# A change to a kernel

A Trainium2 kernel in Tile for eight cores. Each change is traced through the code before it is run; then its result is given, and at the end why.

## The inputs

From the reference program:

~~~python
kernel_name = 'mk_decoder_preln_d1_seqx_r8_ae37d6'
~~~

The reference program's inputs, by name, type and shape, before any split over the cores:

~~~text
x: bfloat16 [32, 64, 512]
ctx_4096: bfloat16 [32, 64, 512]
L0_attn_qkv_w: bfloat16 [12288, 512]
L0_attn_out_w: bfloat16 [512, 4096]
L0_attn_gate_w: bfloat16 [4096, 512]
L0_attn_norm_w: bfloat16 [4096]
L0_xattn_Wq: bfloat16 [64, 64]
L0_xattn_bq: bfloat16 [64]
L0_xattn_Wk: bfloat16 [64, 64]
L0_xattn_bk: bfloat16 [64]
L0_xattn_Wv: bfloat16 [64, 64]
L0_xattn_bv: bfloat16 [64]
L0_ffn_identity: bfloat16 [512, 512]
~~~

## The kernel

This version passes the check below.

~~~python
from contextlib import ExitStack
import ml_dtypes
import numpy as np
import concourse.bass as bass
import concourse.tile as tile
from concourse import mybir
BF = mybir.dt.bfloat16
F32 = mybir.dt.float32
ALU = mybir.AluOpType
ACT = mybir.ActivationFunctionType
AX = mybir.AxisListType
GROUPS = [list(range(8))]
ALL = ("core_a", "core_b", "hbm")
NJ = 4
NH = 4
def input_shard_spec():
    return {
        "L0_attn_qkv_w": (ALL, None),
        "L0_attn_gate_w": (ALL, None),
        "L0_attn_out_w": (None, ALL),
        "L0_attn_norm_w": (ALL,),
    }
def _constants():
    heads, layer, n_layers = 32, 1, 32
    base = 1.0 / 2.0 ** (8.0 / heads)
    factor = 1.0 - layer / (n_layers - 1 + 1e-5) + 1e-5
    slope = base ** (np.arange(heads) + 1.0) * factor
    p = np.arange(128)
    same = (p[:, None] // 64) == (p[None, :] // 64)
    diff = p[None, :] - p[:, None]
    keep = same & (diff >= 0)
    mask = np.where(keep[None], np.exp(-slope[:, None, None] * np.maximum(diff, 0)[None]), 0.0)
    mask = mask.reshape(8, NH, 128, 128).transpose(0, 2, 1, 3).reshape(8, 128, NH * 128)
    ident = np.eye(128)
    sel = np.zeros((128, 4, 128))
    for t in range(4):
        for c in range(16):
            sel[c::16, t, 4 * c + t] = 1.0
    twice = np.zeros((128, 128))
    twice[:64] = np.concatenate([np.eye(64), np.eye(64)], axis=1)
    common = np.concatenate([ident, sel.reshape(128, 512), twice], axis=1)
    return mask.astype(ml_dtypes.bfloat16), common.astype(ml_dtypes.bfloat16)
def kernel(tc, ins, outs):
    nc = tc.nc
    mask_np, common_np = _constants()
    mask_d = nc.inline_tensor(mask_np, name="decay_mask")
    common_d = nc.inline_tensor(common_np, name="ident_sel")
    x, ctx = ins["x"], ins["ctx_4096"]
    qkvw, gw, ow = ins["L0_attn_qkv_w"], ins["L0_attn_gate_w"], ins["L0_attn_out_w"]
    with ExitStack() as es:
        P = es.enter_context(tc.sbuf_pool(name="const", bufs=1))
        W = es.enter_context(tc.sbuf_pool(name="work", bufs=3))
        S = es.enter_context(tc.sbuf_pool(name="small", bufs=4))
        PS = es.enter_context(tc.psum_pool(name="psum", bufs=2))
        es.enter_context(nc.allow_non_contiguous_dma(reason="small parameter vectors"))
        ET = mybir.EngineType
        es.enter_context(tc.manual_schedule(engines={ET.PE, ET.Activation, ET.DVE, ET.SP}))
        common = P.tile([128, 768], BF, name="common")
        ident = common[:, 0:128]
        sel = common[:, 128:640].rearrange("p (t c) -> p t c", t=4)
        twice = common[:, 640:768]
        ctxs = P.tile([128, 4, 512], BF, name="ctxs")
        wqk = P.tile([128, 3, 128], BF, name="wqk")
        bqk = P.tile([128, 3], BF, name="bqk")
        uf = P.tile([128, 1], F32, name="uf")
        bvf = P.tile([128, 1], F32, name="bvf")
        xs = [P.tile([128, 4, 512], BF, name=f"xs{j}") for j in range(NJ)]
        xT = [P.tile([128, 4, 4, 128], BF, name=f"xT{j}") for j in range(NJ)]
        wqkT = P.tile([128, 4, 4, 256], BF, name="wqkT")
        wvT = P.tile([128, 4, 512], BF, name="wvT")
        gT = P.tile([128, 4, 512], BF, name="gT")
        oT = P.tile([128, 4, 512], BF, name="oT")
        iT = P.tile([128, 4, 512], BF, name="iT")
        nw = P.tile([128, 4], BF, name="nw")
        nwf = P.tile([128, 4], F32, name="nwf")
        mask = P.tile([128, 4, 128], BF, name="mask")
        xres = P.tile([128, 3, 512], BF, name="xres")
        ones = P.tile([128, 128], BF, name="ones")
        avg = P.tile([128, 128], BF, name="avg")
        mhalf = P.tile([128, 4], F32, name="mhalf")
        amat = P.tile([128, 128], BF, name="amat")
        wvp = P.tile([128, 128], BF, name="wvp")
        wvD = P.tile([128, 128], BF, name="wvD")
        PT = [P.tile([128, 4, 4, 128], BF, name=f"PT{j}") for j in range(NJ)]
        recv01 = P.tile([128, 514], BF, name="recv01")
        recv2 = P.tile([128, 514], BF, name="recv2")
        recv3 = P.tile([128, 2056], BF, name="recv3")
        gath01 = P.tile([128, 8, 512], BF, name="gath01")
        gath2 = P.tile([64, 8, 512], BF, name="gath2")
        gath3 = [P.tile([64, 8, 256], BF, name=f"gath3{h}") for h in range(2)]
        res01 = P.tile([128, 512], BF, name="res01")
        res2 = P.tile([128, 512], BF, name="res2")
        res3 = [P.tile([128, 256], BF, name=f"res3{h}") for h in range(2)]
        part = {}
        scr = P.tile([128, 1], F32, name="scr")
        warm = P.tile([128, 512], BF, name="warm")
        xv = x.rearrange("(j t h) c f -> j (h c) t f", j=4, t=4, h=2)
        nc.sync.dma_start(out=xs[0][:, 0], in_=xv[0][:, 0])
        nc.scalar.dma_start(out=xs[0][:, 1], in_=xv[0][:, 1])
        nc.gpsimd.dma_start(out=common[:, 0:128], in_=common_d[:, 0:128])
        nc.scalar.dma_start(out=xs[0][:, 2:4], in_=xv[0][:, 2:4])
        nc.vector.memset(warm[:], 0.0)
        nc.vector.memset(wqk[:], 0.0)
        nc.vector.memset(bqk[:], 0.0)
        nc.vector.memset(mhalf[:], -0.5)
        nc.vector.memset(ones[:], 1.0)
        nc.vector.memset(avg[:], 1.0 / 512.0)
        nc.vector.memset(wvD[:], 0.0)
        nc.vector.memset(ctxs[64:128], 0.0)
        nc.scalar.activation(out=nwf[:, 0:1], in_=mhalf[:, 0:1], func=ACT.Silu)
        for i in range(NH):
            nc.sync.dma_start_transpose(out=wvT[:, :, i * 128:(i + 1) * 128],
                                        in_=qkvw[i * 384 + 256:i * 384 + 384, :])
        for i in range(NH):
            nc.sync.dma_start_transpose(out=wqkT[:, :, i, :], in_=qkvw[i * 384:i * 384 + 256, :])
        nc.gpsimd.dma_start(out=mask[:], in_=mask_d[bass.ds(nc.gpsimd.partition_id(), 1), :, :].rearrange("o p (i n) -> (o p) i n", i=4))
        pid = nc.sync.partition_id()
        nc.sync.dma_start(out=xs[1][:], in_=xv[1])
        nc.sync.dma_start(out=ctxs[0:64], in_=ctx.rearrange("(j r) c f -> r c j f", j=4)[bass.ds(pid, 1)].rearrange("o c j f -> (o c) j f"))
        for k, n in enumerate(("L0_xattn_Wq", "L0_xattn_Wk", "L0_xattn_Wv")):
            nc.sync.dma_start(out=wqk[0:64, k, 0:64], in_=ins[n][:, :])
        for k, n in ((0, "L0_xattn_bq"), (2, "L0_xattn_bv")):
            nc.sync.dma_start(out=bqk[0:64, k:k + 1], in_=ins[n].rearrange("(p o) -> p o", o=1))
        nc.sync.dma_start_transpose(out=gT[:], in_=gw[:, :])
        nc.sync.dma_start(out=common[:, 128:768], in_=common_d[:, 128:768])
        nc.sync.dma_start(out=xs[2][:], in_=xv[2])
        nc.sync.dma_start(out=nw[:], in_=ins["L0_attn_norm_w"].rearrange("(i p) -> p i", p=128))
        nc.sync.dma_start(out=xs[3][:], in_=xv[3])
        nc.sync.dma_start_transpose(out=oT[:], in_=ow[:, :])
        def late_loads():
            nc.sync.dma_start_transpose(out=iT[:], in_=ins["L0_ffn_identity"][:, :])
            xrv = x.rearrange("(j r) c f -> r c j f", j=4)[bass.ds(pid, 1)].rearrange("o c j f -> (o c) j f")
            nc.sync.dma_start(out=xres[64:128, 0, :], in_=xrv[:, 1])
            nc.sync.dma_start(out=xres[0:64, 0, :], in_=xrv[:, 0])
            nc.sync.dma_start(out=xres[0:64, 1:3, :], in_=xrv[:, 2:4])
            for k in range(1, 3):
                nc.sync.dma_start(out=xres[64:128, k, :], in_=warm[64:128, :])
            nc.sync.dma_start(out=recv2[64:128, 0:512], in_=warm[64:128, :])
            nc.vector.memset(recv2[64:128, 512:514], 0.0)
        def warm_up(n, tag="mm", bufs=4):
            ps = PS.tile([128, 512], F32, name="pw", tag=tag, bufs=bufs)
            for k in range(n):
                nc.tensor.matmul(ps[:], lhsT=warm[:, 0:128], rhs=warm[:], start=k == 0, stop=k == n - 1)
        def rstd_of(var_ap, n, p, eps, scale, tag):
            t = S.tile([p, n], F32, name=f"ve_{tag}", tag=f"ve_{tag}")
            nc.vector.tensor_scalar(out=t[:], in0=var_ap, scalar1=scale, scalar2=eps, op0=ALU.mult, op1=ALU.add)
            r = S.tile([p, n], F32, name=f"rs_{tag}", tag=f"rs_{tag}")
            nc.gpsimd.tensor_tensor(out=r[:], in0=t[:], in1=mhalf[0:p, 0:n], op=ALU.pow)
            return r
        lnr = {}
        lst = {}
        def ln_stat(j, t):
            if t == 0:
                lst[j] = S.tile([128, 4, 6], F32, name="st4", bufs=2)
            nc.vector.bn_stats(out=lst[j][:, t, :], in_=xs[j][:, t, :])
            if t == 3:
                mv = S.tile([128, 4, 2], F32, name="mv4")
                for u in range(4):
                    nc.vector.bn_aggr(out=mv[:, u, :], in_=lst[j][:, u, :])
                r = rstd_of(mv[:, :, 1], 4, 128, 1e-5, 1.0, "x4")
                for u in range(4):
                    lnr[j, u] = (mv[:, u, 0:1], r[:, u:u + 1])
        def ln_stats(j, t0, n):
            mv = S.tile([128, n, 2], F32, name="mv", tag=f"mv{n}")
            st = S.tile([128, n, 6], F32, name="st", tag=f"st{n}")
            for t in range(n):
                nc.vector.bn_stats(out=st[:, t, :], in_=xs[j][:, t0 + t, :])
            for t in range(n):
                nc.vector.bn_aggr(out=mv[:, t, :], in_=st[:, t, :])
            r = rstd_of(mv[:, :, 1], n, 128, 1e-5, 1.0, f"x{n}")
            for t in range(n):
                lnr[j, t0 + t] = (mv[:, t, 0:1], r[:, t:t + 1])
        def ln_apply(j, t, dst):
            m, r = lnr[j, t]
            (nc.gpsimd if j > 1 else nc.vector).tensor_scalar(out=dst, in0=xs[j][:, t, :], scalar1=m, scalar2=r, op0=ALU.subtract, op1=ALU.mult)
        def ln_head(t):
            xn = W.tile([128, 512], BF, name="xn", bufs=2)
            ln_apply(0, t, xn[:])
            ps = PS.tile([128, 4, 128], BF, name="pxT", tag="sa", bufs=2)
            for k in range(4):
                nc.tensor.transpose(ps[:, k, :], xn[:, k * 128:(k + 1) * 128], ident)
            nc.scalar.copy(out=xT[0][:, t], in_=ps[:])
        xn4 = {}
        def ln_rows(j, t):
            if t == 0:
                xn4[j] = W.tile([128, 4, 512], BF, name="xn4", bufs=2)
            ln_apply(j, t, xn4[j][:, t, :])
            if t == 3:
                nc.sync.dma_start_transpose(out=xT[j][:].rearrange("p t k n -> p (t k) n"),
                                            in_=xn4[j][:].rearrange("p t f -> p (t f)"))
        def xattn_setup():
            tp = PS.tile([128, 258], F32, name="tp", tag="p2", bufs=2)
            nc.tensor.matmul(tp[:, 0:128], lhsT=wqk[:, 0, :], rhs=wqk[:, 1, :], start=True, stop=True)
            nc.tensor.matmul(tp[:, 128:256], lhsT=wqk[:, 2, :], rhs=ident, start=True, stop=True)
            nc.tensor.matmul(tp[:, 256:257], lhsT=wqk[:, 1, :], rhs=bqk[:, 0:1], start=True, stop=True)
            nc.vector.tensor_copy(out=amat[:], in_=tp[:, 0:128])
            nc.vector.tensor_copy(out=wvp[:], in_=tp[:, 128:256])
            nc.vector.tensor_copy(out=uf[:], in_=tp[:, 256:257])
        def xattn_setup2():
            tp = PS.tile([128, 132], F32, name="tp2", tag="p2", bufs=2)
            nc.tensor.matmul(tp[:, 0:64], lhsT=twice, rhs=wvp[:, 0:64], start=True, stop=True)
            nc.tensor.matmul(tp[:, 64:65], lhsT=twice, rhs=bqk[:, 2:3], start=True, stop=True)
            for h in range(2):
                nc.vector.tensor_copy(out=wvD[h * 64:(h + 1) * 64, h * 64:(h + 1) * 64], in_=tp[h * 64:(h + 1) * 64, 0:64])
            nc.vector.tensor_copy(out=bvf[:], in_=tp[:, 64:65])
        qk, prob = {}, {}
        def xattn_qk(j):
            q = W.tile([128, 512], BF, name="xq", bufs=3)
            ps = PS.tile([128, 512], F32, name="pqk", tag="p2", bufs=2)
            nc.tensor.matmul(ps[:], lhsT=amat[:], rhs=ctxs[:, j, :], start=True, stop=True)
            nc.vector.tensor_scalar(out=q[:], in0=ps[:], scalar1=uf[:], scalar2=None, op0=ALU.add)
            qk[j] = q
        def xattn_r(j, t):
            q = qk[j]
            if t == 0:
                prob[j] = (W.tile([128, 4, 512], BF, name="prob", tag="prob", bufs=2),
                           S.tile([128, 4], F32, name="psums"), S.tile([128, 4], F32, name="nmax"))
            pr, sm, nm = prob[j]
            ps = PS.tile([128, 512], F32, name="pR", tag="p2", bufs=2)
            nc.tensor.matmul(ps[:], lhsT=q[:, t * 128:(t + 1) * 128], rhs=ctxs[:, j, :], start=True, stop=True)
            nc.vector.tensor_reduce(out=nm[:, t:t + 1], in_=ps[:], axis=AX.X, op=ALU.max, negate=True)
            nc.scalar.activation(out=pr[:, t, :], in_=ps[:], func=ACT.Exp, bias=nm[:, t:t + 1], accum_out=sm[:, t:t + 1])
        def xattn_scale(j):
            pr, sm, nm = prob[j]
            rc = S.tile([128, 4], F32, name="prec")
            nc.vector.reciprocal(out=rc[:], in_=sm[:])
            for t in range(4):
                nc.vector.tensor_scalar(out=pr[:, t, :], in0=pr[:, t, :], scalar1=rc[:, t:t + 1], scalar2=None, op0=ALU.mult)
            if j < 2:
                nc.sync.dma_start_transpose(out=PT[j][:].rearrange("p t k n -> p (t k) n"),
                                            in_=pr[:].rearrange("p t f -> p (t f)"))
        def prob_transpose(j, t):
            ps = PS.tile([128, 4, 128], BF, name="pPT", tag="p2", bufs=2)
            for k in range(4):
                nc.tensor.transpose(ps[:, k, :], prob[j][0][:, t, k * 128:(k + 1) * 128], ident)
            nc.vector.tensor_copy(out=PT[j][:, t], in_=ps[:])
        qT, kT, gS, vS, GT, SQ, ST = {}, {}, {}, {}, {}, {}, {}
        def proj(j, lhs, func, scale, tag):
            ps = PS.tile([128, 512], F32, name="pj", tag="mm", bufs=4)
            for kk in range(4):
                nc.tensor.matmul(ps[:], lhsT=lhs[:, kk, :], rhs=xT[j][:, :, kk, :], start=kk == 0, stop=kk == 3)
            o = W.tile([128, 512], BF, name=f"o{tag}", tag=f"o{tag}", bufs=4 if tag == "g" else 3)
            nc.scalar.activation(out=o[:], in_=ps[:], func=func, scale=scale)
            return o
        def unit_qk(j, i):
            qT[j, i] = proj(j, wqkT[:, :, i, 0:128], ACT.Silu, 1.0, "q")
            kT[j, i] = proj(j, wqkT[:, :, i, 128:256], ACT.Silu, 1.0, "k")
        def unit_g(j, i):
            gS[j, i] = proj(j, gT[:, :, i * 128:(i + 1) * 128], ACT.Tanh, 0.5, "g")
        psV = {}
        def v_half(j, t, h):
            if h == 0:
                psV[j, t] = PS.tile([128, 512], F32, name="pv", tag="mm", bufs=4)
            sl = slice(h * 256, (h + 1) * 256)
            for kk in range(4):
                nc.tensor.matmul(psV[j, t][:, sl], lhsT=xT[j][:, t, kk, :], rhs=wvT[:, kk, sl], start=kk == 0, stop=kk == 3)
            if h == 1:
                v_done(j, t)
        def unit_v(j, t):
            psV[j, t] = PS.tile([128, 512], F32, name="pv", tag="mm", bufs=4)
            for kk in range(4):
                nc.tensor.matmul(psV[j, t][:], lhsT=xT[j][:, t, kk, :], rhs=wvT[:, kk, :], start=kk == 0, stop=kk == 3)
            v_done(j, t)
        def v_done(j, t):
            ps = psV[j, t]
            o = W.tile([128, 512], BF, name="ov", bufs=7)
            nc.scalar.activation(out=o[:], in_=ps[:], func=ACT.Silu)
            vS[j, t] = o
        def unit_s(j, i):
            ps = PS.tile([128, 4, 128], F32, name="pS", tag="sa")
            for t in range(4):
                sl = slice(t * 128, (t + 1) * 128)
                nc.tensor.matmul(ps[:, t, :], lhsT=kT[j, i][:, sl], rhs=qT[j, i][:, sl], start=True, stop=True)
            o = W.tile([128, 4, 128], BF, name="oS", bufs=4)
            nc.vector.tensor_tensor(out=o[:], in0=ps[:], in1=mask[:, i:i + 1, :].to_broadcast([128, 4, 128]), op=ALU.mult)
            ST[j, i] = o
        def unit_t(j, i, tag="sa"):
            ps = PS.tile([128, 512], F32, name="pA", tag=tag, bufs=2)
            for t in range(4):
                nc.tensor.matmul(ps[:, t * 128:(t + 1) * 128], lhsT=vS[j, t][:, i * 128:(i + 1) * 128],
                                 rhs=ST[j, i][:, t, :], start=True, stop=True)
            g = W.tile([128, 512], BF, name="GT", bufs=6)
            sq = W.tile([128, 512], BF, name="SQ", bufs=4)
            nc.vector.scalar_tensor_tensor(out=g[:], in0=gS[j, i][:], scalar=1.0, in1=ps[:], op0=ALU.add, op1=ALU.mult)
            nc.scalar.activation(out=sq[:], in_=ps[:], func=ACT.Square)
            GT[j, i], SQ[j, i] = g, sq
        psO = {}
        def unit_o(j, t, heads=range(NH)):
            if 0 in heads:
                psO[j, t] = PS.tile([128, 512], F32, name="pO", tag="mm", bufs=4)
            ps = psO[j, t]
            for i in heads:
                nc.tensor.matmul(ps[:], lhsT=GT[j, i][:].rearrange("p (n t) -> p t n", t=4)[:, t, :], rhs=oT[:, i, :],
                                 start=i == 0, stop=i == NH - 1)
            if NH - 1 in heads:
                dst = part[j][:, t, 0:512] if j < 3 else part[j][:, t * 512:(t + 1) * 512]
                if j in (1, 2) or t % 2:
                    nc.scalar.copy(out=dst, in_=ps[:])
                else:
                    nc.vector.tensor_copy(out=dst, in_=ps[:])
        def unit_ohead(j, i):
            for t in range(4):
                unit_o(j, t, (i,))
        def unit_ss(j):
            if j < 3:
                nc.vector.memset(part[j][:, :, 513:514], 0.0)
            ps = PS.tile([128, 4, 2], F32, name="pSS", tag="sa")
            for t in range(4):
                for i in range(NH):
                    nc.tensor.matmul(ps[:, t, 0:1], lhsT=SQ[j, i][:].rearrange("p (n t) -> p t n", t=4)[:, t, :], rhs=ones[:, 0:1],
                                     start=i == 0, stop=i == NH - 1)
            dst = part[j][:, :, 512:513] if j < 3 else part[j][:, 2048:2056].rearrange("p (t w) -> p t w", w=2)[:, :, 0:1]
            nc.vector.tensor_copy(out=dst, in_=ps[:, :, 0:1])
        cc = [None]
        def reduce_to(j, dst):
            with tc.collective(replica_groups=GROUPS, shared_outs=[dst], shared_ins=[part[j][:]], sems=1) as c:
                inc = c.remote_dma_broadcast_einops(dst, part[j][:], remote_sem=c.sems[0],
                                                    reduce="R (S c) t f -> S (c t) f", op=ALU.add)
                c.wait_inc(c.sems[0], inc, acquire=[dst], acquire_for_writing=[part[j][:]])
        def open_last():
            cc[0] = es.enter_context(tc.collective(
                replica_groups=GROUPS, shared_outs=[t[:] for t in (recv3, gath2, *gath3)], sems=5))
        def exchange():
            c = cc[0]
            for sem, sl in ((c.sems[0], slice(0, 1024)), (c.sems[4], slice(1024, 2056))):
                inc = c.remote_dma_broadcast_einops(recv3[:, sl], part[3][:, sl], remote_sem=sem,
                                                    rearrange="R (S c) f -> S (R c) f")
                c.wait_inc(sem, inc, acquire=[recv3[:, sl]])
        def gather(c, sem, dst, src):
            inc = c.remote_dma_broadcast_einops(dst, src, remote_sem=sem, repeat="R p f -> S p R f")
            c.wait_inc(sem, inc, acquire=[dst])
        ov = outs[0].rearrange("(j r) c f -> j c r f", j=NJ)
        def store(eng, j, src, sl=slice(0, 512)):
            eng.dma_start(out=ov[j][:, :, sl], in_=src)
        class Rows:
            pass
        def stats(src, n, tag):
            st = S.tile([n, 6], F32, name=f"st_{tag}", tag=f"st_{tag}")
            mv = S.tile([n, 2], F32, name=f"mv_{tag}", tag=f"mv_{tag}")
            nc.vector.bn_stats(out=st[:], in_=src)
            nc.vector.bn_aggr(out=mv[:], in_=st[:])
            return mv, rstd_of(mv[:, 1:2], 1, n, 1e-5, 1.0, tag)
        def transposed(src, n, tag):
            ps = PS.tile([128, 4, n], BF, name="psT", tag="p2", bufs=2)
            for t in range(4):
                nc.tensor.transpose(ps[:, t, :], src[:, t * 128:(t + 1) * 128], ident[0:n, 0:n])
            o = W.tile([128, 4, n], BF, name=tag, tag=f"{tag}{n}", bufs=1)
            nc.scalar.copy(out=o[:], in_=ps[:])
            return o
        def p2_x1(b):
            n = b.n
            rs = rstd_of(b.recv[:, 512:513], 1, n, 1e-5, 1.0 / 4096.0, f"s{n}")
            b.x1 = W.tile([n, 512], BF, name="x1", tag=f"x1{n}", bufs=1)
            nc.vector.scalar_tensor_tensor(out=b.x1[:], in0=b.recv[:, 0:512], scalar=rs[:], in1=b.xres, op0=ALU.mult, op1=ALU.add)
        def p2_tr1(b):
            b.x1T = transposed(b.x1, b.n, "x1T")
            b.mv1, b.r1 = stats(b.x1[:], b.n, f"y{b.n}")
        def p2_attn(b):
            ps = PS.tile([b.n, 512], F32, name="psX", tag="p2", bufs=2)
            w = 128 // len(b.js)
            for t in range(4):
                for h, j in enumerate(b.js):
                    nc.tensor.matmul(ps[h * w:(h + 1) * w, :], lhsT=b.x1T[:, t, h * w:(h + 1) * w],
                                     rhs=PT[j][:, :, t, :], start=t == 0, stop=t == 3)
            b.yn = W.tile([b.n, 512], BF, name="yn", tag=f"yn{b.n}", bufs=1)
            nc.vector.tensor_scalar(out=b.yn[:], in0=ps[:], scalar1=b.mv1[:, 0:1], scalar2=b.r1[:], op0=ALU.subtract, op1=ALU.mult)
        def p2_o(b):
            n = b.n
            ps = PS.tile([n, 512], F32, name="psV", tag="p2", bufs=2)
            nc.tensor.matmul(ps[:], lhsT=wvD[0:n, 0:n], rhs=b.yn[:], start=True, stop=True)
            b.x2 = W.tile([n, 512], BF, name="x2", tag=f"x2{n}", bufs=1)
            nc.vector.scalar_tensor_tensor(out=b.x2[:], in0=ps[:], scalar=bvf[0:n, :], in1=b.x1[:], op0=ALU.add, op1=ALU.add)
        def p2_tr2(b):
            b.x2T = transposed(b.x2, b.n, "x2T")
            b.mv2, b.r2 = stats(b.x2[:], b.n, f"z{b.n}")
        def p2_ffn(b):
            ps = PS.tile([b.n, 512], F32, name="psF", tag="p2", bufs=2)
            for t in range(4):
                nc.tensor.matmul(ps[:], lhsT=b.x2T[:, t, :], rhs=iT[:, t, :], start=t == 0, stop=t == 3)
            nc.vector.scalar_tensor_tensor(out=b.res[:], in0=ps[:], scalar=b.r2[:], in1=b.x2[:], op0=ALU.mult, op1=ALU.add)
        def p2_out01(b):
            with tc.collective(replica_groups=GROUPS, shared_outs=[gath01[:]], sems=1) as c:
                gather(c, c.sems[0], gath01[:], b.res[:])
            for h in range(2):
                store(nc.sync, h, gath01[h * 64:(h + 1) * 64])
        def p2_out2(b):
            gather(cc[0], cc[0].sems[1], gath2[:], b.res[0:64, :])
            store(nc.sync, 2, gath2[:])
        b01, b2 = Rows(), Rows()
        b01.n, b01.js, b01.recv, b01.xres, b01.res = 128, (0, 1), recv01, xres[:, 0, :], res01
        b2.n, b2.js, b2.recv, b2.xres, b2.res = 128, (2,), recv2, xres[:, 1, :], res2
        def tail():
            HS = (slice(0, 256), slice(256, 512))
            ps = [PS.tile([128, 256], F32, name="psY", tag="mm", bufs=4) for _ in range(2)]
            def add(t, h):
                nc.tensor.matmul(ps[h][:], lhsT=sel[:, t, :], rhs=recv3[:, t * 512 + h * 256:t * 512 + h * 256 + 256],
                                 start=t == 0, stop=t == 3)
            for t in range(2):
                for h in range(2):
                    add(t, h)
            psS = PS.tile([128, 2], F32, name="psS", tag="sa", bufs=2)
            for t in range(4):
                nc.tensor.matmul(psS[:], lhsT=sel[:, t, :], rhs=recv3[:, 2048 + 2 * t:2050 + 2 * t], start=t == 0, stop=t == 3)
            for h in range(2):
                for t in range(2, 4):
                    add(t, h)
            rs = rstd_of(psS[:, 0:1], 1, 128, 1e-5, 1.0 / 4096.0, "s128")
            x1 = W.tile([128, 512], BF, name="x1", tag="x1t", bufs=1)
            x1b = W.tile([128, 512], BF, name="x1b", bufs=1)
            x1T = W.tile([128, 4, 128], BF, name="x1T", tag="x1Tt", bufs=1)
            st = S.tile([128, 2, 6], F32, name="st1t")
            mv1 = S.tile([128, 2], F32, name="mv_y128", tag="mv_y128")
            for h in range(2):
                nc.vector.scalar_tensor_tensor(out=x1[:, HS[h]], in0=ps[h][:], scalar=rs[:], in1=xres[:, 2, HS[h]],
                                               op0=ALU.mult, op1=ALU.add)
            warm_up(3)
            for h in range(2):
                psx = PS.tile([128, 2, 128], BF, name="psT", tag="p2", bufs=2)
                for t in range(2):
                    lo = (2 * h + t) * 128
                    nc.tensor.transpose(psx[:, t, :], x1[:, lo:lo + 128], ident)
                nc.scalar.copy(out=x1T[:, 2 * h:2 * h + 2], in_=psx[:])
            for h in range(2):
                nc.vector.bn_stats(out=st[:, h, :], in_=x1[:, HS[h]])
            nc.vector.bn_aggr(out=mv1[:], in_=st[:].rearrange("p a b -> p (a b)"))
            r1 = rstd_of(mv1[:, 1:2], 1, 128, 1e-5, 1.0, "y128")
            nc.scalar.activation(out=x1b[:], in_=x1[:], func=ACT.Identity, bias=bvf[:])
            psA = PS.tile([128, 512], F32, name="psX", tag="sa", bufs=2)
            for t in range(4):
                nc.tensor.matmul(psA[:], lhsT=x1T[:, t, :], rhs=PT[3][:, :, t, :], start=t == 0, stop=t == 3)
            yn = W.tile([128, 512], BF, name="yn", tag="ynt", bufs=1)
            for h in range(2):
                nc.vector.tensor_scalar(out=yn[:, HS[h]], in0=psA[:, HS[h]], scalar1=mv1[:, 0:1], scalar2=r1[:],
                                        op0=ALU.subtract, op1=ALU.mult)
            psX = [PS.tile([128, 512], F32, name="psX2", tag="mm", bufs=4) for _ in range(2)]
            psT = PS.tile([128, 4, 128], F32, name="psX2T", tag="p2", bufs=2)
            for p in psX:
                nc.tensor.matmul(p[:], lhsT=ident, rhs=x1b[:], start=True, stop=False, skip_group_check=True)
            for t in range(4):
                nc.tensor.matmul(psT[:, t, :], lhsT=x1b[:, t * 128:(t + 1) * 128], rhs=ident,
                                 start=t == 0, stop=False, skip_group_check=True)
            for h in range(2):
                nc.tensor.matmul(psX[0][:, HS[h]], lhsT=wvD[:], rhs=yn[:, HS[h]], start=False, stop=h == 1,
                                 skip_group_check=True)
                for t in (2 * h, 2 * h + 1):
                    nc.tensor.matmul(psT[:, t, :], lhsT=yn[:, t * 128:(t + 1) * 128], rhs=wvD[:],
                                     start=False, stop=t == 3, skip_group_check=True)
            nc.tensor.matmul(psX[1][:], lhsT=wvD[:], rhs=yn[:], start=False, stop=True, skip_group_check=True)
            x2T = W.tile([128, 4, 128], BF, name="x2T", tag="x2Tt", bufs=1)
            nc.scalar.copy(out=x2T[:], in_=psT[:])
            mv2, r2 = stats(psX[0][:], 128, "z128")
            x2 = W.tile([128, 512], BF, name="x2", tag="x2t", bufs=1)
            nc.scalar.copy(out=x2[:], in_=psX[1][:])
            c = cc[0]
            for h in range(2):
                sl = slice(h * 256, (h + 1) * 256)
                psF = PS.tile([128, 256], F32, name="psF", tag="sa", bufs=2)
                for t in range(4):
                    nc.tensor.matmul(psF[:], lhsT=x2T[:, t, :], rhs=iT[:, t, sl], start=t == 0, stop=t == 3)
                nc.vector.scalar_tensor_tensor(out=res3[h][:], in0=psF[:], scalar=r2[:], in1=x2[:, sl], op0=ALU.mult, op1=ALU.add)
                gather(c, c.sems[2 + h], gath3[h][:], res3[h][0:64, :])
                store(nc.scalar if h == 0 else nc.sync, 3, gath3[h][:], sl)
        def weights_o():
            nc.vector.tensor_scalar(out=nwf[:], in0=nw[:], scalar1=0.5, scalar2=None, op0=ALU.mult)
            for i in range(NH):
                nc.gpsimd.tensor_scalar(out=oT[:, i, :], in0=oT[:, i, :], scalar1=nwf[:, i:i + 1], scalar2=None, op0=ALU.mult)
        def ffn_setup():
            ps = PS.tile([128, 512], F32, name="psI", tag="p2", bufs=2)
            for t in range(4):
                nc.tensor.matmul(ps[:], lhsT=avg[:], rhs=iT[:, t, :], start=t == 0, stop=t == 3)
            for t in range(4):
                nc.vector.tensor_tensor(out=iT[:, t, :], in0=iT[:, t, :], in1=ps[:], op=ALU.subtract)
        side = {}
        def beside(key, fn, *a):
            side.setdefault(key, []).append((fn, a))
        def step(key, fn, *a):
            fn(*a)
            for f, b in side.get(key, ()):
                f(*b)
        def exp_table():
            nc.scalar.activation(out=scr[:], in_=mhalf[:, 0:1], func=ACT.Exp)
        def spread(j, keys_s, keys_r):
            for t in range(4):
                beside(keys_s[t], ln_stat, j, t)
            for t in range(4):
                beside(keys_r[t], ln_rows, j, t)
        beside((0, "Q2"), xattn_setup)
        beside((1, "V3"), late_loads)
        spread(1, [(0, "Q0")] * 2 + [(0, "Q1")] * 2, [(0, "Q2")] * 4)
        beside((0, "Q3"), xattn_setup2)
        beside((0, "Q3"), xattn_qk, 0)
        beside((0, "Q3"), xattn_qk, 1)
        beside((2, "V1"), xattn_qk, 2)
        beside((3, "V0"), xattn_qk, 3)
        rs = [(j, t) for j in range(4) for t in range(4)]
        slots = [(0, k) for k in ("G2", "T1", "G3")]
        slots += [(1, k) for k in ("G0", "O0", "G1", "O1", "G2")]
        slots += [(2, "G1"), (2, "G3")] + [(3, f"O{t}") for t in range(4)] + [(3, "G0"), (3, "G1")]
        beside((3, "O0"), exp_table)
        for (j, t), key in zip(rs, slots):
            beside(key, xattn_r, j, t)
            if t == 3:
                beside(key if j < 3 else (3, "G2"), xattn_scale, j)
        for t in range(4):
            beside((3, ("O2", "O3", "G0", "G1")[t]), prob_transpose, 2, t)
            beside((3, f"Q{t}"), prob_transpose, 3, t)
        beside((0, "G2"), weights_o)
        spread(2, [(1, f"V{t}") for t in range(4)], [(1, "Q0")] * 4)
        spread(3, [(1, f"Q{t}") for t in range(4)], [(1, "Q3")] * 4)
        beside((2, "Q1"), ffn_setup)
        beside((2, "V2"), reduce_to, 0, recv01[0:64, :])
        beside((2, "O3"), reduce_to, 1, recv01[64:128, :])
        beside((3, "O3"), reduce_to, 2, recv2[0:64, :])
        for fn, key in zip((p2_x1, p2_tr1, p2_attn, p2_o, p2_tr2, p2_ffn, p2_out01),
                           ((2, "Q2"), (2, "Q3"), (2, "G0"), (2, "G2"), (2, "G3"), (3, "V1"), (3, "V2"))):
            beside(key, fn, b01)
        beside((3, "G0"), open_last)
        for fn, key in zip((p2_x1, p2_tr1, p2_attn, p2_o, p2_tr2, p2_ffn, p2_out2),
                           ((3, "G3"), (3, "Q0"), (3, "Q1"), (3, "Q2"), (3, "Q3"), (3, "X"), (3, "X"))):
            beside(key, fn, b2)
        for j in range(3):
            beside((j, "Q3"), exp_table)
        warm_up(10)
        ln_stats(0, 0, 1)
        ln_stats(0, 1, 1)
        ln_head(0)
        warm_up(2)
        ln_stats(0, 2, 1)
        ln_head(1)
        v_half(0, 0, 0)
        ln_stats(0, 3, 1)
        v_half(0, 1, 0)
        ln_head(2)
        v_half(0, 0, 1)
        v_half(0, 1, 1)
        ln_head(3)
        step((0, "V2"), unit_v, 0, 2)
        step((0, "V3"), unit_v, 0, 3)
        for j in range(NJ):
            if j:
                for t in range(4):
                    step((j, f"V{t}"), unit_v, j, t)
                    if t == 0:
                        unit_t(j - 1, 3)
                part[j - 1] = W.tile([128, 4, 514], BF, name="part", bufs=2)
            if j > 1:
                for t in range(4):
                    if t == 2:
                        unit_ss(j - 1)
                    step((j, f"O{t}"), unit_o, j - 1, t)
            if j < NJ - 1:
                for i in range(NH):
                    step((j, f"Q{i}"), unit_qk, j, i)
                    if i:
                        unit_s(j, i - 1)
                for i in range(NH):
                    step((j, f"G{i}"), unit_g, j, i)
                    if i == 0:
                        unit_s(j, 3)
                    else:
                        step((j, f"T{i - 1}"), unit_t, j, i - 1)
                    if j == 1:
                        if i == 1:
                            unit_ss(j - 1)
                        step((j, f"O{i}"), unit_o, j - 1, i)
            else:
                for i in range(NH):
                    step((j, f"G{i}"), unit_g, j, i)
                for i in range(NH):
                    step((j, f"Q{i}"), unit_qk, j, i)
                    if i:
                        unit_s(j, i - 1)
                    if i > 1:
                        unit_t(j, i - 2)
        j = NJ - 1
        part[j] = W.tile([128, 2056], BF, name="part", bufs=2)
        nc.vector.memset(part[j][:, 2048:2056], 0.0)
        unit_ohead(j, 0)
        unit_s(j, 3)
        unit_t(j, 2, "p2")
        unit_ohead(j, 1)
        unit_t(j, 3)
        unit_ohead(j, 2)
        unit_ohead(j, 3)
        unit_ss(j)
        step((j, "X"), exchange)
        warm_up(1)
        tail()
~~~

## The check

Each version is built for the chip and then run in the instruction-level simulator with its race detector on. The run must end, and the outputs must be finite and agree with the reference within bounds. A version can fail by a data race, a semaphore race, a deadlock, NaN or inf, wrong values, a read of memory that it has not written, or a refusal by the build. The simulator fills memory that was never written with NaN and refuses most reads of bytes that still belong to an earlier tile. Tile gives a tile its slot at its first write; tiles of one tag take their slots in the order in which the code first writes them, while other ready work may be reordered; a deadlock over slots is found when the kernel is built. The race detector takes semaphore waits and drains, with what follows from them, as order. Queue order serves between TensorE's matmuls and transposes, except in the row-tile case below; on another engine it does not order a compute instruction's write after an earlier compute instruction's read, whatever the distance. It also counts as data races, when nothing orders them, two engines on one PSUM bank and 32-partition quadrant, reads included; two matmuls from different row tiles of one tiling mode into one bank and quadrant; and two Pool instructions in which different Q7 cores both read or both write the same 16 partitions, the cores being counted from each operand's start partition. A wait on an engine's compute instruction covers its earlier compute instructions. Most reads of SBUF or PSUM bytes last written under another tensor's name are refused, padding included.

## Change 1, to the kernel above

~~~diff
--- before.py
+++ after.py
@@ -280,7 +280,7 @@
                 nc.tensor.matmul(ps[:, t * 128:(t + 1) * 128], lhsT=vS[j, t][:, i * 128:(i + 1) * 128],
                                  rhs=ST[j, i][:, t, :], start=True, stop=True)
             g = W.tile([128, 512], BF, name="GT", bufs=6)
-            sq = W.tile([128, 512], BF, name="SQ", bufs=4)
+            sq = W.tile([128, 512], BF, name="SQ", bufs=6)
             nc.vector.scalar_tensor_tensor(out=g[:], in0=gS[j, i][:], scalar=1.0, in1=ps[:], op0=ALU.add, op1=ALU.mult)
             nc.scalar.activation(out=sq[:], in_=ps[:], func=ACT.Square)
             GT[j, i], SQ[j, i] = g, sq
@@ -489,7 +489,7 @@
         spread(1, [(0, "Q0")] * 2 + [(0, "Q1")] * 2, [(0, "Q2")] * 4)
         beside((0, "Q3"), xattn_setup2)
         beside((0, "Q3"), xattn_qk, 0)
-        beside((0, "Q3"), xattn_qk, 1)
+        beside((0, "G0"), xattn_qk, 1)
         beside((2, "V1"), xattn_qk, 2)
         beside((3, "V0"), xattn_qk, 3)
         rs = [(j, t) for j in range(4) for t in range(4)]
@@ -500,9 +500,9 @@
         for (j, t), key in zip(rs, slots):
             beside(key, xattn_r, j, t)
             if t == 3:
-                beside(key if j < 3 else (3, "G2"), xattn_scale, j)
+                beside(key if j < 3 else (3, "G3"), xattn_scale, j)
         for t in range(4):
-            beside((3, ("O2", "O3", "G0", "G1")[t]), prob_transpose, 2, t)
+            beside((3, ("O3", "G0", "G1", "G2")[t]), prob_transpose, 2, t)
             beside((3, f"Q{t}"), prob_transpose, 3, t)
         beside((0, "G2"), weights_o)
         spread(2, [(1, f"V{t}") for t in range(4)], [(1, "Q0")] * 4)
@@ -560,7 +560,7 @@
                     else:
                         step((j, f"T{i - 1}"), unit_t, j, i - 1)
                     if j == 1:
-                        if i == 1:
+                        if i == 2:
                             unit_ss(j - 1)
                         step((j, f"O{i}"), unit_o, j - 1, i)
             else:
~~~

### Trace

1. Hunks in order.
 - `SQ` bufs 4 to 6 in pool `work`: two more [128, 512] bf16 slots, 2 × 1024 bytes per partition.
 - `xattn_qk(1)` moves from key (0,"Q3") to (0,"G0"): PSUM tag `p2`, tag `xq`.
 - `xattn_scale(3)` moves from (3,"G2") to (3,"G3"): `prob[3]`, `prec`.
 - `prob_transpose(2, t)` moves from O2,O3,G0,G1 to O3,G0,G1,G2: tag `p2`, `PT[2]`.
 - `unit_ss(0)` moves from i==1 to i==2 within j==1: tag `sa`, `SQ[0,*]`, `part[0]` columns 512 and 513.

2. Space. Large tiles of `const` sum to about 120.3 kB per partition. In `work`, xn 2048, xn4 8192, xq 3072, prob 8192, oq/ok/og 10240, ov 7168, oS 4096, GT 6144, SQ now 6144, part 8224, the 128-row p2 tiles 5120 and the tail tiles 6144 give 74,784. Together that is about 195 kB. The small pool adds a few kB. The Trainium skill's SBUF page gives about 208 KiB (212,992 bytes) usable, so over 10 kB remains. No PSUM tag changes its size or count.

3. Is the moved `qk[1]` written before its first reader? `slots` gives (0,0)→(0,G2), (0,1)→(0,T1), (0,2)→(0,G3), (0,3)→(1,G0), (1,0)→(1,O0). The first reader of `qk[1]` is `xattn_r(1,0)` at (1,O0), long after (0,G0). Its inputs `amat` and `uf` come from `xattn_setup` at (0,Q2), and `ctxs` from an early DMA and memset. The `xq` tiles still come in order 0,1,2,3 over 3 slots; `qk[3]` at (3,V0) reuses the slot of `qk[0]`, last read at (1,G0). Its `p2` tile is filled by one matmul and drained by one DVE op within the function, so no `p2` tile is left open.

4. Does key (3,"G3") run, and early enough? The else branch at j=3 calls `step((j, f"G{i}"), ...)` for i=0..3, then Q0..Q3. `xattn_r(3,3)` is at (3,G1), so `sm` is complete at G3. The readers `prob_transpose(3,t)` sit at Q0..Q3, after the scale. For j=3 the scale issues no DMA transpose (`if j < 2`). At (3,G3) the scale is registered before `p2_x1`, so DVE does it before any wait on `recv2`.

5. `prob_transpose(2,t)`: `xattn_scale(2)` runs at (3,O1), because (2,3) maps to (3,O1). The transposes at O3, G0, G1 and G2 follow it. `PT[2]` is read by `p2_attn(b2)` at (3,Q1), after G2 has written t=3. Could the `prob` slot be taken first? Two slots hold `prob[2]` and `prob[3]`, and no later prob tile exists. At O3 the list is `xattn_r(3,1)`, the transpose, then `reduce_to(2)`. Each `pPT` tile is drained by the `tensor_copy` that follows, so the two `p2` slots alternate.

6. `unit_ss(0)` and SQ slots. `unit_t` allocates `SQ[0,0..2]` in j=0, then `SQ[0,3]` at j=1 after V0: numbers 1 to 4. At i=1 `unit_t(1,0)` takes number 5, at i=2 `unit_t(1,1)` takes number 6, and only then does `unit_ss(0)` read `SQ[0,0..3]`. With six slots neither write waits on it. Number 7, `SQ[1,2]` at i=3, reuses the slot of `SQ[0,0]`, whose reads now precede it in PE order. Middle trip: number 11, `SQ[2,2]`, reuses `SQ[1,0]`, read by `unit_ss(1)` at j=2 before (2,O2). Last: `unit_ss(2)` runs before (3,O2), and j=3's SQ tiles come later at Q2 onward.

7. Can tag `sa` (2 slots) close a cycle around i=2? The order is pS(1,3) A, pA(1,0) B, pA(1,1) A, pSS B, pA(1,2) A. Draining pA(1,0) and pA(1,1) needs GT numbers 5 and 6 of 6 slots, both free. GT number 7, at i=3, waits for `unit_o(0,3)`, which is later on PE. That matmul uses tag `mm`; its earlier tenants are drained by Act `Tanh` or copies placed before the waiting DVE op. pSS is drained before that op too, so PE reaches `unit_o(0,3)`.

8. Is `part[0]` whole before it is sent? `memset` covers column 513 and `tensor_copy` covers 512 at i=2; `unit_o` covers 0:512 through i=3. `reduce_to(0)` is at (2,V2). Slot reuse by `part[2]` comes at j=3, behind `acquire_for_writing=[part[j][:]]`. All columns are written first.

9. Weighing. No fault was found. The riskiest new access is `SQ[1,1]` being written ahead of the reads in the later `unit_ss(0)`; `bufs=6` closes it by giving that tile its own slot. The forecast is a pass.

Verdict before the run: it passes the check (chance of passing: 94 in 100).

### Result

The version passed the check.

## Why change 1 passed

A near version deadlocked:

~~~text
concourse.bass_interp.DeadlockException: Deadlock detected!
Tile SQ_727 (needed by I-729, InstActivation from kernel.py::285) is waiting for a slot of tag 'SQ' (without tag= or offset=, a tile's tag is its name) of pool 'work' (bufs=4); all of that tag's slots are held by SQ_453, SQ_481, SQ_505, SQ_523.
Tile pSS_768 (needed by I-769, InstMatmult from kernel.py::310) is waiting for a slot of tag 'sa' of pool 'psum' (bufs=2); all of that tag's slots are held by pA_721, pA_758.
If the tiles on a line above must be live at the same time, raise bufs= for their tag or give some of them another tag.
[cut]
~~~

From that version to this one:

~~~diff
--- before.py
+++ after.py
@@ -281,5 +281,5 @@
                                  rhs=ST[j, i][:, t, :], start=True, stop=True)
             g = W.tile([128, 512], BF, name="GT", bufs=6)
-            sq = W.tile([128, 512], BF, name="SQ", bufs=4)
+            sq = W.tile([128, 512], BF, name="SQ", bufs=6)
             nc.vector.scalar_tensor_tensor(out=g[:], in0=gS[j, i][:], scalar=1.0, in1=ps[:], op0=ALU.add, op1=ALU.mult)
             nc.scalar.activation(out=sq[:], in_=ps[:], func=ACT.Square)
~~~

The weakest place is `if i == 2: unit_ss(j - 1)` in the j=1 pass. `unit_t(1,0)` and `unit_t(1,1)` now both come before the `pSS` tile of `unit_ss(0)`, and all three use tag `sa`, which has two slots. A `pA` slot comes free only after the DVE op and the `Square` activation have read it, and `Square` needs an `SQ` slot.

With `bufs=4`, the four slots hold `SQ[0,0..3]`, whose readers are the matmuls of `unit_ss(0)`. The fifth tile, `SQ[1,0]`, therefore waits. The message fits this: `SQ_727` waits on `SQ_453, SQ_481, SQ_505, SQ_523`, while `pSS_768` waits on `pA_721, pA_758`, read here as `pA(1,0)` and `pA(1,1)`. `pSS` needs `pA(1,0)` drained, which needs an `SQ` slot, which needs `pSS`.

`bufs=6` gives `SQ[1,0]` and `SQ[1,1]` their own slots, so both `Square` writes proceed and `pSS` gets a bank. In the starting kernel `i == 1` put `pSS` straight after `pA(1,0)`, so the second `sa` slot was open to it and four `SQ` slots sufficed. The rule, that a slot is freed only after its readers, comes from the message and the code.

On a chip. No chip run of this version is shown, and a pass in the simulator leaves that open.

The trace in hindsight. The forecast was right. Steps 6 and 7 decided it: six `SQ` slots let tiles 5 and 6 be written before `unit_ss(0)`, and the `sa` order pS, pA, pA, pSS, pA then drains.

Step 9 is false in "The riskiest new access is `SQ[1,1]`". The deciding tile is `SQ[1,0]`, the fifth: the message shows it waiting, and its `Square` is what frees `pA(1,0)` for `pSS`. By the code five slots would already break that cycle (not run).

The other counts hold: 74,784 bytes in `work`, about 120.3 kB in `const`, tile 11 as `SQ[2,2]` taking the slot of `SQ[1,0]`. The pass settles the doubts over the moved `p2` work in steps 3 to 5.

To carry over. When a reader of several tiles is moved later past more producers, count the slots of its source tag and of the PSUM tag it shares with those producers together, because a producer's PSUM tile drains only if its output tile can get a slot.
